# A change to a kernel

A Trainium2 kernel in raw Bass. Each change is traced through the code before it is run; then its result is given, and at the end why.

## The inputs

From the reference program:

~~~python
kernel_name = 'mk_gnn_resnorm_d2_gnn_r64_b9f274'
~~~

The reference program's inputs, by name, type and shape:

~~~text
x: float32 [100000, 128]
src: int32 [25000]
dst: int32 [25000]
edge_attr_3: float32 [25000, 3]
L0_gnn_W1: float32 [128, 131]
L0_gnn_b1: float32 [128]
L0_gnn_W2: float32 [128, 256]
L1_gnn_Wq: float32 [3, 128, 128]
L1_gnn_bq: float32 [3, 128]
L1_gnn_Wk: float32 [3, 128, 128]
L1_gnn_bk: float32 [3, 128]
L1_gnn_Wv: float32 [3, 128, 128]
L1_gnn_bv: float32 [3, 128]
L1_gnn_Ws: float32 [3, 128, 128]
L1_gnn_bs: float32 [3, 128]
~~~

## The kernel

This version passes the check below. Parts that the changes do not touch are left out, as marked.

~~~python
import numpy as np
import concourse.bass as bass
from concourse import mybir
from concourse.alu_op_type import AluOpType as ALU
from contextlib import ExitStack
FP32 = mybir.dt.float32
BF16 = mybir.dt.bfloat16
I32 = mybir.dt.int32
U8 = mybir.dt.uint8
ACT = mybir.ActivationFunctionType
N_NODES, N_EDGES, D = 100000, 25000, 128
P = 128
J = 4
T = P * J
NT = -(-N_EDGES // T)
NC = NT * J
NS = NC * P
HC = NC // 2
LAYERS = 3
DENSE_TILES = -(-N_NODES // T)
UNROLL = 4
FIRST = -UNROLL
SPLIT = 96
SKIP_AT = LAYERS * (D + 1)
LAST_AT = SKIP_AT + LAYERS * D
NBIAS = LAST_AT + D
BIG = 1.0e30
EPS = 1e-5
SKIP = 1.0e6
def iterations_end(last):
    return UNROLL * -(-(NT + last + 1) // UNROLL)
MAP_LAST, SRC_LAST, DST_LAST, A_LAST, B_LAST = 0, 7, 7, 4, 7
A_EVERY = 4
FIRSTM_AT = (1, 3, 5, 7, NT, NT + 1, NT + 3, NT + 5)
DST_NODES_UNTIL = 48
MAP_NODES = FIRST
SRC_NODES = MAP_NODES + iterations_end(MAP_LAST) - FIRST
DST_NODES = SRC_NODES + iterations_end(SRC_LAST) - FIRST
A_NODES = [DST_NODES + DST_NODES_UNTIL - FIRST + l * (iterations_end(A_LAST) - FIRST) // A_EVERY for l in range(LAYERS)]
def gnn_program(nc, x, xsrc_idx, xdst_idx, slot_ids, dst_pad, wT, w1a, w1b, w2a, w2b,
                wqT, wkT, bq, wv, bv, ws, bs, bs_col, out):
    ctx = ExitStack()
    with ctx:
        def sb(name, shape, dt=FP32):
            return ctx.enter_context(nc.sbuf_tensor(name, shape, dt))
        def pb(name, shape=(P, 512), dt=FP32):
            return ctx.enter_context(nc.psum_tensor(name, list(shape), dt))
        def sem(name):
            return ctx.enter_context(nc.semaphore(name))
        U = [nc.dram_tensor(f"u{l}", (2 * NS, D), FP32).ap() for l in range(LAYERS)]
        msg_d = nc.dram_tensor("msg_d", (NS, D), FP32).ap()
        hs_d = nc.dram_tensor("hs_d", (NS, D), FP32).ap()
        skip_d = nc.dram_tensor("skip_d", (NS, D), FP32).ap()
        map_d = nc.dram_tensor("map_d", (N_NODES, 1), FP32).ap()
        found_d = nc.dram_tensor("found_d", (NT, P, J), FP32).ap()
        srcslot_d = nc.dram_tensor("srcslot_d", (NT, P, J), I32).ap()
        scat_d = nc.dram_tensor("scat_d", (NT, P, J), I32).ap()
        ord_d = nc.dram_tensor("ord_d", (1, NS), U8).ap()
        ident = sb("ident", [P, P])
        one = sb("one", [1, P])
        w1a_s, w2a_s, w2b_s = sb("w1a_s", [P, D]), sb("w2a_s", [P, D]), sb("w2b_s", [P, D])
# ... lines 62 to 82 left out
        xr = sb("xr", [P, 4, J, D])
        xT = sb("xT", [P, 2, T])
        yb = sb("yb", [P, 2, J, D])
# ... lines 86 to 120 left out
        lg = sb("lg", [P, 2, J])
        junk = sb("junk", [P, J, D + 1])
        estat = sb("estat", [P, J, 6])
        emv = sb("emv", [P, 2, J, 2])
        ers, eri, ebias = sb("ers", [P, J]), sb("eri", [P, 2, J]), sb("ebias", [P, 2, J])
        bank = [pb(f"bank{k}") for k in range(8)]
        s_w, s_b, s_seg, s_mapset, s_id, s_iota = (sem(n) for n in ("s_w", "s_b", "s_seg", "s_mapset", "s_id", "s_iota"))
        skip_in = [sem(f"skip_in{k}") for k in range(4)]
        x_in = [sem(f"x_in{k}") for k in range(4)]
        o_out = [sem(f"o_out{k}") for k in range(2)]
        dA, dB, dC, dD, dE, dF = (sem(f"pe_d{n}") for n in "ABCDEF")
        xT_r, x1T_r, h1T_r, h2T_r = (sem(n) for n in ("xT_r", "x1T_r", "h1T_r", "h2T_r"))
        cN = sem("cN")
        sqN, oN = sem("sqN"), sem("oN")
        KN, KT = 6, 4
        Z, Y, X1 = 1, 2, 5
        block = ctx.enter_context(nc.Block())
        def pipeline(eng, step, last, nodes_from=None, every=1, nodes_until=None, back=10):
            end, block = iterations_end(last), UNROLL * every
            def node_at(i):
                if nodes_from is None or i % every or (nodes_until is not None and i >= nodes_until):
                    return None
                return nodes_from + (i - FIRST) // every
            def stages(i):
                edge = [0 <= i - s < NT for s in range(-2, back + 1)]
                n = node_at(i - i % every)
                return edge + [n is not None and 0 <= n - s < DENSE_TILES for s in range(-3, 11)]
            def run(i, known, turn=0):
                n = node_at(known)
                if n is None:
                    node = (0, 0, lambda s: False)
                else:
                    node = (turn * UNROLL + n if known is not i else n, n % UNROLL, lambda s: 0 <= n - s < DENSE_TILES)
                step(i, known % UNROLL, lambda s: 0 <= known - s < NT, node)
            i = FIRST
            while i < end:
                blocks = 0
                while i + block * (blocks + 1) <= end and all(
                        stages(k) == stages(i) for k in range(i + block * blocks, i + block * (blocks + 1))):
                    blocks += 1
                if blocks > 1:
                    with eng.Fori(0, blocks) as r:
                        for k in range(i, i + block):
                            run(r * block + k, k, r)
                    i += block * blocks
                else:
                    for k in range(i, i + UNROLL):
                        run(k, k)
                    i += UNROLL
        def settle(eng):
            eng.sem_inc(s_passed, 1)
        def after(eng, chain, n):
            if not (isinstance(n, int) and n <= 0):
                eng.wait_ge(chain, n)
        def count(base, t, k=1):
            return t * k + (base + k)
        def slot_count(base, t, u, ring, by=16):
            return (t - u) * (by // ring) + (base + by)
        def node_slots(ring, u):
            return 16 * len(range(u, DENSE_TILES, ring))
        def in_slot(ring, u, phases, by=16):
            return by * phases * len(range(u, NT, ring))
        def bias_rows(at, n, copies):
            return biases[:, at:at + n].unsqueeze(1).broadcast_to([SPLIT, copies, n])
        def node_row(t):
            return t * T if not isinstance(t, int) else min(t * T, N_NODES - T)
        def rows_of(a, r0):
            return a[bass.ds(r0, T), :].rearrange("(p j) f -> p j f", p=P)
        def step_at(i, step):
            return i * KN + (step - KN)
        def node_load(sp, i, u, on):
            if on(-2):
                t, k = i + 2, (u + 2) % 4
                if not isinstance(t, int) or t >= 4:
                    sp.wait_ge(cN, step_at(t - 3, Y))
                sp.dma_start(xr[:, k], rows_of(x, node_row(t))).then_inc(x_in[k], 16)
        def node_store(sp, i, u, on):
            if on(9):
                t, k = i - 9, (u - 9) % 2
                sp.wait_ge(oN, count(0, t))
                if isinstance(t, int) and t == DENSE_TILES - 1:
                    sp.wait_ge(o_out[1 - k], node_slots(2, 1 - k))
                sp.dma_start(rows_of(out, node_row(t)), ob[:, k]).then_inc(o_out[k], 16)
        def node_pe(pe, i, u, on):
            if on(0):
                t, k = i, u % 4
                pe.wait_ge(x_in[k], slot_count(0, t, k, 4))
                if on(5):
                    pe.wait_ge(h1T_r, count(0, i - 5))
                elif on(1):
                    pe.wait_ge(xT_r, count(0, i - 1))
                for j in range(J):
                    mm = nc.tensor.transpose(bank[0][:, j * P:(j + 1) * P], xr[:, k, j, :], ident[:, :])
                mm.then_inc(dA, 1)
            if on(6):
                t, k = i - 6, (u - 6) % 2
                pe.wait_ge(h2T_r, count(0, t))
                pe.wait_ge(x1T_r, count(0, min(i - 4, DENSE_TILES - 1) if isinstance(i, int) else i - 4))
                if on(7) and not on(4):
                    pe.wait_ge(cN, step_at(i - 1, Z))
                nc.tensor.matmul(bank[2][:, :].rearrange("p (j f) -> p j f", j=J), parts[:, :],
                                 bias_rows(LAST_AT, D, J), start=True, stop=False)
                for j in range(J):
                    mm = nc.tensor.matmul(bank[2][:, j * P:(j + 1) * P], h2T[:, k, j * P:(j + 1) * P], ws_s[:, 2, :],
                                          start=False, stop=j == J - 1)
                mm.then_inc(dF, 1)
            if on(1):
                t, k = i - 1, (u - 1) % 2
                pe.wait_ge(xT_r, count(0, t))
                if on(6):
                    pe.wait_ge(h2T_r, count(0, i - 6))
                elif on(2):
                    pe.wait_ge(cN, step_at(i - 1, Y))
                for j in range(J):
                    mm = nc.tensor.matmul(bank[1][:, j * P:(j + 1) * P], xT[:, k, j * P:(j + 1) * P], w2a_s[:, :],
                                          start=True, stop=True)
                mm.then_inc(dB, 1)
            if on(4):
                t, k = i - 4, u % 2
                pe.wait_ge(x1T_r, count(0, t))
                pe.wait_ge(xT_r, count(0, min(i, DENSE_TILES - 1) if isinstance(i, int) else i))
                if on(5) and not on(0):
                    pe.wait_ge(h1T_r, count(0, t - 1))
                nc.tensor.matmul(bank[0][:, :], ws_s[:, 0, :], x1T[:, k, :], start=True, stop=True).then_inc(dD, 1)
            if on(3):
                t, k = i - 3, (u - 3) % 4
                pe.wait_ge(cN, step_at(t + 2, X1))
                if on(6):
                    pe.wait_ge(cN, step_at(i, Z))
                elif on(4):
                    pe.wait_ge(x1T_r, count(0, i - 4))
                for j in range(J):
                    mm = nc.tensor.transpose(bank[2][:, j * P:(j + 1) * P], x1[:, k, j, :], ident[:, :])
                mm.then_inc(dC, 1)
            if on(5):
                t, k = i - 5, (u - 5) % 2
                pe.wait_ge(h1T_r, count(0, t))
                pe.wait_ge(cN, step_at(min(i, DENSE_TILES) if isinstance(i, int) else i, Y))
                if on(6) and not on(1):
                    pe.wait_ge(h2T_r, count(0, t - 1))
                nc.tensor.matmul(bank[1][:, :], ws_s[:, 1, :], h1T[:, k, :], start=True, stop=True).then_inc(dE, 1)
        def node_x(act, i, u, on):
            if on(0):
                t, k = i, u % 2
                act.wait_ge(dA, count(0, t))
                if on(2):
                    act.wait_ge(dB, count(0, t - 2))
                nc.scalar.activation(xT[:, k, :], bank[0][:, :], ACT.Copy).then_inc(xT_r, 1)
        def node_act(act, i, u, on):
            if on(2) or on(7):
                act.wait_ge(cN, step_at(i, 0))
                root(mv[:, (u - 1) % 2, before(on), :, 1], rs[:, before(on)], sqN)
            if on(4):
                t, k = i - 4, u % 2
# ... lines 275 to 284 left out
            if on(5):
                t, k = i - 5, (u - 5) % 2
                act.wait_ge(dE, count(0, t))
                if on(7):
                    act.wait_ge(dF, count(0, t - 2))
                nc.scalar.activation(h2T[:, k, :], bank[1][:, :], ACT.Relu, bias=bscol_s[:, 1:2]).then_inc(h2T_r, 1)
        def node_out(act, i, u, on):
            if on(8):
                t, k = i - 8, u % 2
                act.wait_ge(cN, step_at(i - 1, 5))
                if on(10):
                    act.wait_ge(o_out[k], slot_count(0, t - 2, k, 2))
                for j in range(J):
                    op = nc.scalar.activation(ob[:, k, j, :], zb[:, u % 4, j, :], ACT.Identity,
                                              scale=ri[:, u % 4, 0, j:j + 1], bias=fbias[:, u % 4, j:j + 1])
                op.then_inc(oN, 1)
        def passed(dve, chain, at):
            after(dve, chain, at)
            dve.sem_inc(chain, 1)
        def sums(dve, rows, chain, at):
            after(dve, chain, at)
            for src, st in rows:
                for j in range(J):
                    op = nc.vector.bn_stats(st[:, j, :], src[:, j, :])
            op.then_inc(chain, 1)
        def means(dve, rows, chain, at):
            dve.wait_ge(chain, at)
            settle(dve)
            for st, m in rows:
                for j in range(J):
                    op = nc.vector.bn_aggr(m[:, j, :], st[:, j, :])
            op.then_inc(chain, 1)
        def root(variance, r, done):
            nc.scalar.activation(r, variance, ACT.Sqrt, bias=eps_s[:, 0:1]).then_inc(done, 1)
        def minus_mean(out, m, inv):
            return nc.vector.scalar_tensor_tensor(out, m[:, :, 0], -1.0, inv, ALU.mult, ALU.mult)
        def before(on):
            return slice(0 if on(7) else 1, 2 if on(2) else 1)
        def has_sums(on):
            return on(1) or on(6)
        def had_sums(on):
            return on(2) or on(7)
        def node_zy(dve, i, u, on):
            if not (has_sums(on) or had_sums(on)):
                return
            at = step_at(i, 0)
            after(dve, cN, at - 1)
            if on(6):
                dve.wait_ge(dF, count(0, i - 6))
                if on(10):
                    dve.wait_ge(oN, count(0, i - 10))
                nc.vector.tensor_tensor(zb[:, (u - 6) % 4], bank[2][:, :].rearrange("p (j f) -> p j f", j=J),
                                        x1[:, (u - 6) % 4], ALU.add).then_inc(cN, 1)
            else:
                passed(dve, cN, at)
            if on(1):
                dve.wait_ge(dB, count(0, i - 1))
                nc.vector.scalar_tensor_tensor(yb[:, (u - 1) % 2], bank[1][:, :].rearrange("p (j f) -> p j f", j=J), 0.0,
                                               xr[:, (u - 1) % 4], ALU.max, ALU.add).then_inc(cN, 1)
            else:
                passed(dve, cN, at + 1)
        def node_inv(dve, i, u, on):
            at = step_at(i, 0)
            if had_sums(on):
                dve.wait_ge(sqN, count(0, i - 2))
                nc.vector.reciprocal(ri[:, (u - 7) % 4, before(on)], rs[:, before(on)]).then_inc(cN, 1)
            elif has_sums(on):
                passed(dve, cN, at + 2)
        def node_sums(dve, i, u, on):
            at = step_at(i, 0)
            if has_sums(on):
                sums(dve, [(zb[:, (u - 6) % 4], stat[:, 0])] * on(6) + [(yb[:, (u - 1) % 2], stat[:, 1])] * on(1), cN, at + 2)
            elif had_sums(on):
                passed(dve, cN, at + 3)
        def node_norm(dve, i, u, on):
            at, r = step_at(i, 0), (u - 1) % 2
            if had_sums(on):
                dve.wait_ge(cN, at + 3)
                if on(7):
                    op = minus_mean(fbias[:, (u - 7) % 4], mv[:, r, 0], ri[:, (u - 7) % 4, 0])
                if on(2):
                    for j in range(J):
                        op = nc.vector.tensor_scalar(x1[:, (u - 2) % 4, j, :], yb[:, u % 2, j, :], mv[:, r, 1, j, 0:1],
                                                     ri[:, (u - 7) % 4, 1, j:j + 1], ALU.subtract, ALU.mult)
                op.then_inc(cN, 1)
            elif has_sums(on):
                passed(dve, cN, at + 4)
        def node_means(dve, i, u, on):
            at, r = step_at(i, 0), u % 2
            if has_sums(on):
                means(dve, [(stat[:, 0], mv[:, r, 0])] * on(6) + [(stat[:, 1], mv[:, r, 1])] * on(1), cN, at + 4)
            elif had_sums(on):
                passed(dve, cN, at + 5)
        def edge_inv(dve, s, k, i, u, on, chain, at, roots):
            if on(s + 1):
                dve.wait_ge(e_sq, count(roots, i - s - 1))
                nc.vector.reciprocal(eri[:, (u - s - 1) % 2], ers[:, :]).then_inc(chain, 1)
            elif on(s):
                passed(dve, chain, at + k)
        def edge_sums(dve, s, k, i, u, on, chain, at, src):
            if on(s):
                sums(dve, [(src, estat)], chain, at + k)
            elif on(s + 1):
                passed(dve, chain, at + k + 1)
        def edge_means(dve, s, k, i, u, on, chain, at):
            if on(s):
                means(dve, [(estat, emv[:, (u - s) % 2])], chain, at + k + 2)
            elif on(s + 1):
                passed(dve, chain, at + k + 3)
        def edge_minus_mean(dve, s, k, i, u, on, chain, at):
            r = (u - s - 1) % 2
            if on(s + 1):
                dve.wait_ge(chain, at + k + 1)
                minus_mean(ebias[:, r], emv[:, r], eri[:, r]).then_inc(chain, 1)
            elif on(s):
                passed(dve, chain, at + k + 2)
        def edge_rows(a, t, base=0):
            return a[bass.ds(t * T + base, T), :].rearrange("(j p) f -> p j f", p=P)
# ... lines 403 to 425 left out
        bi_in = [sem(f"bi_in{k}") for k in range(4)]
        s_tail, s_row, s_crow, s_col, s_chain = (sem(n) for n in ("s_tail", "s_row", "s_crow", "s_col", "s_chain"))
        s_lt, s_exp, s_al, s_at, s_arg = (sem(n) for n in ("s_lt", "s_exp", "s_al", "s_at", "s_arg"))
        s_p0, s_p1, s_p2, s_ordout, s_ordin, s_scout = (sem(n) for n in ("s_p0", "s_p1", "s_p2", "s_ordout", "s_ordin", "s_scout"))
        s_prep, s_fixi, s_fixg, s_fixw, s_fd, s_fc, s_fo, s_wt = (sem(n) for n in (
            "s_prep", "s_fixi", "s_fixg", "s_fixw", "s_fd", "s_fc", "s_fo", "s_wt"))
        s_fin = [sem(f"s_fin{k}") for k in range(2)]
        s_vl = sem("s_vl")
        s_passed = sem("s_passed")
        e_sq = sem("e_sq")
        e_o = sem("e_o")
        a_k = sem("a_k")
        def chunk_rows(v):
            return v.rearrange("p (j f) -> p j f", j=J)
        def wait_all(eng, pairs):
            for s, n in pairs:
                eng.wait_ge(s, n)
        node_end = [(o_out[k], node_slots(2, k)) for k in range(2)]
        prep_end = [(s_w, 160), (s_p0, 2), (s_ordin, 16), (s_scout, 16), (s_mapset, 16)]
        map_end = [(m_out[k], in_slot(4, k, 1, 64)) for k in range(4)]
        src_end = [(q[k], in_slot(2, k, 1)) for q in S_out for k in range(2)] + [(s_prep, len(FIRSTM_AT))]
        dst_end = [(q[k], in_slot(2, k, 1)) for q in (t_out, f_out) for k in range(2)]
        def nodes_seen(l):
            if l == LAYERS - 1:
                return node_end
            n = A_NODES[l + 1]
            return ([(q, min(n - s, DENSE_TILES)) for q, s in ((xT_r, 0), (x1T_r, 3), (h1T_r, 4), (h2T_r, 5), (oN, 8))]
                    + [(cN, min(n - 1, DENSE_TILES + 6) * KN)])
        def a_end(l):
            return ([(ah_out[k], in_slot(4, k, l + 1)) for k in range(4)]
                    + [(as_out[k], in_slot(2, k, l + 1)) for k in range(2)]
                    + [(a_v[0], 5 * NT * (l + 1))] + nodes_seen(l))
        def b_end(l):
            return ([(b_out[k], in_slot(2, k, l + 1)) for k in range(2)] + [(b_v[1], 4 * NT * (l + 1))]
                    if l < LAYERS - 1 else [])
        def select(t, k, weight, done, chunks=range(J)):
            for j in chunks:
                cols = bass.ds(t * T + j * P, P)
                c = bass.ds(t * J + j, 1)
                if weight is None:
                    op = nc.vector.tensor_scalar(sel[:, k, j, :], ordrow[:, cols], ordcol[:, c], None, ALU.is_equal)
                else:
                    op = nc.vector.tensor_scalar(sel[:, k, j, :], ordrow[:, cols], ordcol[:, c], weight[:, c],
                                                 ALU.is_equal, ALU.mult)
            if j == J - 1:
                op.then_inc(done, 1)
        def carry(dve, t, k, j, ps, chain, at):
            after(dve, chain, at + j)
            before = g1T[:, k, j * P - 1:j * P] if j else g1T[:, 1 - k, T - 1:T]
            if isinstance(t, int) and t == 0 and j == 0:
                before = zcol[:, :]
            nc.vector.scalar_tensor_tensor(g1T[:, k, j * P:(j + 1) * P], firstm[:, bass.ds(t * T + j * P, P)],
                                           before, ps[:, j * P:(j + 1) * P], ALU.mult, ALU.add).then_inc(chain, 1)
        def over_chunks_dve(dve, q, kind, a, b, o):
            rev = kind == "back"
# ... lines 481 to 483 left out
            def within(initial):
                for k in range(2):
                    w = slice(None, None, -1) if rev else slice(None)
                    op = nc.vector.tensor_tensor_scan(o[:, k, w], a[:, k, w], b[:, k, w],
                                                      incol[:, k:k + 1] if initial is None else initial, *ops)
                return op
            within(first).then_inc(s_tail, 1)
            nc.vector.memset(crow[:, NC:NC + 1] if rev else crow[:, 0:1], first).then_inc(s_chain, 1)
            dve.wait_ge(s_row, q + 1)
            ends = bank[6][0:1, 0:NC]
# ... lines 494 to 497 left out
            dve.wait_ge(s_col, q + 1)
            nc.vector.tensor_copy(incol[:, :], bank[7][0:HC, 0:2]).then_inc(s_chain, 1)
            dve.wait_ge(s_chain, 3 * q + 2)
            within(None).then_inc(s_chain, 1)
            dve.wait_ge(s_chain, 3 * q + 3)
        def over_chunks_pe(pe, q, kind, o):
            rev = kind == "back"
# ... lines 505 to 512 left out
            pe.wait_ge(s_crow, q + 1)
            pe.wait_ge(s_chain, 3 * q + 1)
            f = 1 if rev else 0
            for k in range(2):
# ... lines 517 to 519 left out
        def ends_view(shift):
            return bass.AP(dst_pad.tensor, shift, [[P, HC], [HC * P, 2], [1, P]])
# ... lines 522 to 525 left out
        def _(sp):
            for a, b in ((w1a_s, w1a), (w1b_s, w1b), (w2a_s, w2a), (w2b_s, w2b)):
                sp.dma_start(a[:, :], b).then_inc(s_w, 16)
            for a, b in ((ws_s, ws), (wv_s, wv), (wqT_s, wqT), (wkT_s, wkT)):
                sp.dma_start(a[:, :, :], b).then_inc(s_w, 16)
            sp.dma_start(bq_s[:, :], bq).then_inc(s_w, 16)
            sp.dma_start(bscol_s[:, :], bs_col).then_inc(s_w, 16)
            for a, shift in ((dp, 0), (di, 1), (dn, 2)):
                sp.dma_start(a[:, :, :], ends_view(shift)).then_inc(s_seg, 16)
# ... lines 535 to 537 left out
            sp.dma_start(bias_rest[:, 0:LAYERS * D], bass.AP(bv.tensor, 0, [[0, SPLIT], [1, LAYERS * D]])).then_inc(s_b, 16)
            sp.wait_ge(s_p0, 1)
            sp.dma_start(map_d.rearrange("(p n) o -> p (n o)", p=125), minus[0:125, :]).then_inc(s_mapset, 16)
            sp.wait_ge(s_p1, 1)
            sp.dma_start(bass.AP(ord_d.tensor, 0, [[P, HC], [HC * P, 2], [1, P]]), ordb[:, :, :]).then_inc(s_ordout, 16)
            sp.wait_ge(s_ordout, 16)
            sp.dma_start(ordrow[:, :], bass.AP(ord_d.tensor, 0, [[0, P], [1, NS]])).then_inc(s_ordin, 16)
            sp.wait_ge(s_p2, 1)
            sp.dma_start(scat_d.rearrange("t p j -> p t j"),
                         idx_all[:, :].rearrange("p (t j) -> p t j", j=J)).then_inc(s_scout, 16)
            wait_all(sp, prep_end)
            def map_step(i, u, on, node):
                node_load(sp, *node)
                if on(-2):
                    t, k = i + 2, (u + 2) % 4
                    if not isinstance(t, int) or t >= 4:
                        sp.wait_ge(m_out[k], slot_count(0, t - 4, k, 4, 64))
                        settle(sp)
                    sp.dma_start(gi[:, k, :], scat_d[bass.ds(t, 1)].rearrange("o p j -> p (o j)")).then_inc(i_in[k], 16)
                    sp.dma_start(slotv[:, k, :], slot_ids[bass.ds(t, 1)].rearrange("o p j -> p (o j)")).then_inc(i_in[k], 16)
                node_store(sp, *node)
            pipeline(sp, map_step, MAP_LAST, MAP_NODES)
            wait_all(sp, map_end)
            def src_step(i, u, on, node):
                node_load(sp, *node)
                if on(-2):
                    t, k = i + 2, (u + 2) % 4
                    if not isinstance(t, int) or t >= 4:
                        sp.wait_ge(g_in[k], slot_count(0, t - 4, k, 4, 64))
                        settle(sp)
                    sp.dma_start(gi[:, k, :], xsrc_idx[bass.ds(t, 1)].rearrange("o p j -> p (o j)")).then_inc(
                        i_in[k], 16)
                if on(0):
                    t, k = i, u % 2
                    if on(2):
                        sp.wait_ge(s_e[1], count(0, t - 2))
                        settle(sp)
                    sp.dma_start(wt[:, k, :], wT[:, bass.ds(t * T, T)]).then_inc(w_in[k], 16)
                if on(2):
                    t, k = i - 2, u % 2
                    sp.wait_ge(s_a[1], count(0, t))
                    settle(sp)
                    sp.dma_start(edge_rows(msg_d, t), mrow[:, k]).then_inc(S_out[0][k], 16)
                if on(3):
                    t, k = i - 3, (u - 3) % 2
                    sp.wait_ge(s_v[0], (i - 2) * 5 + 4)
                    settle(sp)
                    sp.dma_start(edge_rows(U[0], t, NS), e1[:, k]).then_inc(S_out[1][k], 16)
                if on(6):
                    t, k = i - 6, u % 2
                    sp.wait_ge(s_a[4], count(0, t))
                    settle(sp)
                    sp.dma_start(edge_rows(U[1], t, NS), r1[:, k]).then_inc(S_out[2][k], 16)
                if on(7):
                    t, k = i - 7, (u - 7) % 2
                    sp.wait_ge(s_a[6], count(0, t))
                    settle(sp)
                    sp.dma_start(edge_rows(U[2], t, NS), r2[:, k]).then_inc(S_out[3][k], 16)
                node_store(sp, *node)
# ... lines 597 to 632 left out
            def fix(l):
                sp.wait_ge(s_fixg, 32 * (l + 1))
                for k in range(2):
                    sp.dma_start(bass.AP(U[l].tensor, (k * HC * P + P - 1) * D, [[P * D, HC], [1, D]]),
                                 fixrow[:, k, :]).then_inc(s_fixw, 16)
                sp.wait_ge(s_fixw, 32 * (l + 1))
# ... lines 639 to 697 left out
        def _(gp):
# ... lines 699 to 706 left out
            gp.wait_ge(s_id, 5)
            wait_all(gp, prep_end)
            def map_step(i, u, on, node):
                if on(-1):
                    t, k = i + 1, (u + 1) % 4
                    gp.wait_ge(i_in[k], slot_count(0, t, k, 4, 32))
                    settle(gp)
                    for j in range(J):
                        gp.indirect_dma_start(map_d, bass.IndirectOffsetOnAxis(gi[:, k, j:j + 1], 0), slotv[:, k, j:j + 1],
                                              None, bounds_check=N_NODES - 1, oob_is_err=False).then_inc(m_out[k], 16)
            pipeline(gp, map_step, MAP_LAST, MAP_NODES)
            wait_all(gp, map_end)
            def src_step(i, u, on, node):
                if isinstance(i, int) and i in FIRSTM_AT:
                    n = FIRSTM_AT.index(i) * NS // len(FIRSTM_AT)
                    piece = slice(n, n + NS // len(FIRSTM_AT))
                    nc.gpsimd.tensor_scalar(firstm[:, piece], ordrow[:, piece], 0.0, None, ALU.is_equal).then_inc(s_prep, 1)
                if on(-1):
                    t, k = i + 1, (u + 1) % 4
                    gp.wait_ge(i_in[k], slot_count(in_slot(4, k, 1, 32), t, k, 4, 16))
                    if not isinstance(t, int) or t >= 4:
                        gp.wait_ge(s_e[0], count(0, t - 4))
                        gp.wait_ge(s_v[0], (t - 4) * 5 + 1)
                        settle(gp)
                    for j in range(J):
                        gp.indirect_dma_start(er[:, k, j, 0:D], None, x, bass.IndirectOffsetOnAxis(gi[:, k, j:j + 1], 0)
                                              ).then_inc(g_in[k], 16)
# ... lines 734 to 759 left out
                def a_step(i, u, on, node, l=l):
                    if on(0):
                        t, k = i, u % 4
                        gp.wait_ge(ai_in[k], slot_count(in_slot(4, k, l), t, k, 4))
                        if not isinstance(t, int) or t >= 4:
                            gp.wait_ge(a_v[0], count(l * NT * 5, t - 4, 5))
                            gp.wait_ge(ah_out[k], slot_count(in_slot(4, k, l), t - 4, k, 4))
                            settle(gp)
                        for j in range(J):
                            gp.indirect_dma_start(er[:, k, j, 0:D], None, U[l],
                                                  bass.IndirectOffsetOnAxis(gi[:, k, j:j + 1], 0)).then_inc(ag_in[k], 16)
# ... lines 771 to 774 left out
            def out_step(i, u, on, node):
                if on(7):
                    t, k = i - 7, (u - 7) % 4
                    k2 = (u - 7) % 2
                    gp.wait_ge(bi_in[k], slot_count(0, t, k, 4))
                    gp.wait_ge(e_o, count(NT, t))
                    settle(gp)
                    for j in range(J):
                        gp.indirect_dma_start(out, bass.IndirectOffsetOnAxis(gi[:, k, j:j + 1], 0), e1[:, k2, j, :],
                                              None, bounds_check=N_NODES - 1, oob_is_err=False).then_inc(s_fin[k2], 16)
# ... lines 785 to 787 left out
        def _(pe):
            pe.wait_ge(s_id, 5)
            pe.wait_ge(s_w, 160)
            pe.wait_ge(s_p0, 2)
            for l in range(LAYERS):
                nc.tensor.matmul(bank[l][:, 0:D + 1], wqT_s[:, l, :], wkT_s[:, l, :], start=True, stop=True)
# ... lines 794 to 807 left out
            over_chunks_pe(pe, 0, "back", va)
            wait_all(pe, prep_end)
            pipeline(pe, lambda i, u, on, node: node_pe(pe, *node), MAP_LAST, MAP_NODES)
            wait_all(pe, map_end)
            def src_step(i, u, on, node):
                if on(0):
                    k = u % 4
                    pe.wait_ge(g_in[k], slot_count(0, i, k, 4, 64))
                    if on(6):
                        pe.wait_ge(s_a[4], count(0, i - 6))
                    elif on(1):
                        pe.wait_ge(s_a[0], count(0, i - 1))
                    for j in range(J):
                        mm = nc.tensor.transpose(bank[3][:, j * P:(j + 1) * P], er[:, k, j, 0:D], ident[:, :])
                    mm.then_inc(s_e[0], 1)
                node_pe(pe, *node)
                if on(1):
                    t, k = i - 1, (u - 1) % 2
                    pe.wait_ge(s_a[0], count(0, t))
                    pe.wait_ge(w_in[k], slot_count(0, t, k, 2))
                    if on(6):
                        pe.wait_ge(s_a[5], count(0, i - 6))
                    elif on(2):
                        pe.wait_ge(s_a[1], count(0, i - 2))
                    for j in range(J):
                        c = slice(j * P, (j + 1) * P)
                        nc.tensor.matmul(bank[4][:, c], eT[:, k, c], w1a_s[:, :], start=True, stop=False)
                        mm = nc.tensor.matmul(bank[4][:, c], wt[:, k, c], w1b_s[:, :], start=False, stop=True)
                    mm.then_inc(s_e[1], 1)
                    if on(7):
                        pe.wait_ge(s_a[6], count(0, i - 7))
                    elif on(2):
                        pe.wait_ge(s_v[0], (i - 2) * 5 + 1)
                    for j in range(J):
                        c = slice(j * P, (j + 1) * P)
                        mm = nc.tensor.matmul(bank[5][:, c], eT[:, k, c], w2a_s[:, :], start=True, stop=True)
                    mm.then_inc(s_e[2], 1)
                if on(3):
# ... lines 846 to 852 left out
                if on(4):
                    t, k = i - 4, u % 2
                    pe.wait_ge(s_a[2], count(0, t))
                    if on(5):
                        pe.wait_ge(s_a[3], count(0, t - 1))
                    nc.tensor.matmul(bank[7][:, :], ws_s[:, 0, :], e1T[:, k, :], start=True, stop=True).then_inc(s_e[4], 1)
                if on(5):
                    t, k = i - 5, (u - 5) % 2
                    pe.wait_ge(s_a[3], count(0, t))
                    pe.wait_ge(s_a[0], count(0, min(i, NT - 1) if isinstance(i, int) else i))
                    if on(6) and not on(0):
                        pe.wait_ge(s_a[4], count(0, t - 1))
                    for j in range(J):
                        mm = nc.tensor.transpose(bank[3][:, j * P:(j + 1) * P], g1T[:, k, j * P:(j + 1) * P], ident[:, :])
                    mm.then_inc(s_e[5], 1)
                    pe.wait_ge(s_a[1], count(0, min(i - 1, NT - 1) if isinstance(i, int) else i - 1))
                    if on(6) and not on(1):
                        pe.wait_ge(s_a[5], count(0, t - 1))
                    nc.tensor.matmul(bank[4][:, :], ws_s[:, 1, :], g1T[:, k, :], start=True, stop=True).then_inc(s_e[6], 1)
                if on(6):
                    t, k = i - 6, u % 2
                    pe.wait_ge(s_a[5], count(0, t))
                    pe.wait_ge(s_v[0], (min(i - 1, NT - 1) if isinstance(i, int) else i - 1) * 5 + 1)
                    if on(7) and not on(1):
                        pe.wait_ge(s_a[6], count(0, t - 1))
# ... lines 878 to 992 left out
        def _(act):
            def edge_out(k, y):
                for j in range(J):
                    op = nc.scalar.activation(e1[:, k, j, :], y[:, j, :], ACT.Identity,
                                              scale=eri[:, k, j:j + 1], bias=ebias[:, k, j:j + 1])
                op.then_inc(e_o, 1)
            wait_all(act, prep_end)
            def map_step(i, u, on, node):
                node_x(act, *node)
                node_act(act, *node)
                node_out(act, *node)
            pipeline(act, map_step, MAP_LAST, MAP_NODES)
            wait_all(act, map_end)
            def src_step(i, u, on, node):
                if on(0):
                    act.wait_ge(s_e[0], count(0, i))
                    if on(2):
                        act.wait_ge(s_e[2], count(0, i - 2))
                    nc.scalar.activation(eT[:, u % 2, :], bank[3][:, :], ACT.Copy).then_inc(s_a[0], 1)
                node_x(act, *node)
                node_act(act, *node)
                if on(2):
                    act.wait_ge(s_v[0], (i - 1) * 5)
                    root(emv[:, u % 2, :, 1], ers[:, :], e_sq)
                if on(1):
                    t, k = i - 1, (u - 1) % 2
                    act.wait_ge(s_e[1], count(0, t))
                    if on(3):
                        act.wait_ge(S_out[0][k], slot_count(0, t - 2, k, 2))
                    nc.scalar.activation(mrow[:, k], chunk_rows(bank[4][:, :]), ACT.Relu).then_inc(s_a[1], 1)
                if on(3):
                    t, k = i - 3, (u - 3) % 2
                    act.wait_ge(s_e[3], count(0, t))
                    if on(5):
                        act.wait_ge(s_e[4], count(0, t - 2))
                    nc.scalar.activation(e1T[:, k, :], bank[6][:, :], ACT.Copy).then_inc(s_a[2], 1)
                if on(4):
                    t, k = i - 4, u % 2
                    act.wait_ge(s_e[4], count(0, t))
                    if on(6):
                        act.wait_ge(s_e[6], count(0, t - 2))
                    nc.scalar.activation(g1T[:, k, :], bank[7][:, :], ACT.Relu, bias=bscol_s[:, 0:1]).then_inc(s_a[3], 1)
                if on(5):
                    t, k = i - 5, (u - 5) % 2
                    act.wait_ge(s_e[5], count(0, t))
                    if on(7):
                        act.wait_ge(S_out[2][k], slot_count(0, t - 2, k, 2))
                    nc.scalar.activation(r1[:, k], chunk_rows(bank[3][:, :]), ACT.Copy).then_inc(s_a[4], 1)
                    act.wait_ge(s_e[6], count(0, t))
                    if on(7):
                        act.wait_ge(s_e[7], count(0, t - 2))
                    nc.scalar.activation(g2T[:, k, :], bank[4][:, :], ACT.Relu, bias=bscol_s[:, 1:2]).then_inc(s_a[5], 1)
                if on(6):
                    t, k = i - 6, u % 2
                    act.wait_ge(s_e[7], count(0, t))
                    if on(8):
                        act.wait_ge(S_out[3][k], slot_count(0, t - 2, k, 2))
                    nc.scalar.activation(r2[:, k], chunk_rows(bank[5][:, :]), ACT.Copy).then_inc(s_a[6], 1)
                node_out(act, *node)
# ... lines 1052 to 1096 left out
                def b_step(i, u, on, node, l=l, b0=b0):
                    if on(4):
                        t, k = i - 4, u % 2
                        act.wait_ge(b_e[1], count(b0, t))
                        if on(6):
                            act.wait_ge(b_out[k], slot_count(in_slot(2, k, l), t - 2, k, 2))
                        nc.scalar.activation(e1[:, k], chunk_rows(bank[2 + u % 4][:, :]), ACT.Relu).then_inc(b_a, 1)
# ... lines 1104 to 1125 left out
        def _(dve):
            steps = [1]
            def link(op):
                steps[0] += 1
                op.then_inc(s_vl, 1)
                dve.wait_ge(s_vl, steps[0])
            nc.vector.memset(eps_s[:, :], EPS)
            nc.vector.memset(minus[:, :], -1.0).then_inc(s_p0, 1)
            nc.vector.memset(parts[:, :], 0.0).then_inc(s_vl, 1)
            dve.wait_ge(s_vl, 1)
            for k in range(0, SPLIT, 32):
                nc.vector.memset(parts[k:k + 1, :], 1.0)
            dve.wait_ge(s_w, 160)
            dve.wait_ge(s_p0, 1)
            for l in range(LAYERS):
                op = nc.vector.tensor_scalar(bq_wide[:, l * SPLIT:(l + 1) * SPLIT], minus[:, 0:SPLIT], 0.0, bq_s[:, l:l + 1],
                                             ALU.mult, ALU.add)
            op.then_inc(s_p0, 1)
            dve.wait_ge(s_seg, 64)
            link(nc.vector.tensor_tensor(va[:, :, :], di[:, :, :], dp[:, :, :], ALU.not_equal))
# ... lines 1146 to 1179 left out
            link(nc.vector.tensor_copy(nolast_row[:, :], bank[6][0:1, NC:2 * NC]))
            link(nc.vector.tensor_scalar(nb_row[:, :], nostart_row[:, :], -1.0, BIG, ALU.add, ALU.mult))
            dve.wait_ge(s_iota, 1)
            link(nc.vector.tensor_copy(vd[:, :, :], slot_i[:, :, :]))
            nc.vector.tensor_tensor(vc[:, :, :], vd[:, :, :], last[:, :, :], ALU.mult).then_inc(s_fixi, 1)
            dve.wait_ge(s_fixi, 1)
            over_chunks_dve(dve, 0, "back", notlast, vc, va)
            link(nc.vector.tensor_copy(fixidx[:, :], va[:, :, P - 1]))
            wait_all(dve, prep_end)
            def map_step(i, u, on, node):
                for part in (node_zy, node_inv, node_sums, node_norm, node_means):
                    part(dve, *node)
            pipeline(dve, map_step, MAP_LAST, MAP_NODES)
            wait_all(dve, map_end)
            def src_step(i, u, on, node):
                chain, at = s_v[0], (i - 1) * 5
                node_zy(dve, *node)
                if on(1):
                    after(dve, chain, at - 1)
                    dve.wait_ge(s_e[2], count(0, i - 1))
                    nc.vector.scalar_tensor_tensor(ey[:, (u - 1) % 2], chunk_rows(bank[5][:, :]), 0.0,
                                                   er[:, (u - 1) % 4, :, 0:D], ALU.max, ALU.add).then_inc(chain, 1)
                elif on(2):
                    passed(dve, chain, at)
                node_inv(dve, *node)
                edge_inv(dve, 1, 1, i, u, on, chain, at, 0)
                node_sums(dve, *node)
                edge_sums(dve, 1, 1, i, u, on, chain, at, ey[:, (u - 1) % 2])
                node_norm(dve, *node)
                if on(2):
                    t, k = i - 2, u % 2
                    dve.wait_ge(chain, at + 2)
                    if on(4):
                        dve.wait_ge(S_out[1][k], slot_count(0, t - 2, k, 2))
                        dve.wait_ge(s_e[3], count(0, t - 2))
                    for j in range(J):
                        op = nc.vector.tensor_scalar(e1[:, k, j, :], ey[:, k, j, :], emv[:, k, j, 0:1], eri[:, k, j:j + 1],
                                                     ALU.subtract, ALU.mult)
                    op.then_inc(chain, 1)
                elif on(1):
                    passed(dve, chain, at + 3)
                node_means(dve, *node)
                edge_means(dve, 1, 1, i, u, on, chain, at)
            pipeline(dve, src_step, SRC_LAST, SRC_NODES)
            wait_all(dve, src_end)
            def dst_step(i, u, on, node):
                chain, at = t_v[2], (i - 4) * 5
                def add_carry(j):
                    if on(2):
                        carry(dve, i - 2, u % 2, j, bank[4 + 2 * (u % 2)], t_v[1], (i - 2) * 4)
# ... lines 1230 to 1240 left out
                if on(4):
                    after(dve, chain, at - 1)
                    nc.vector.scalar_tensor_tensor(ey[:, u % 4], chunk_rows(bank[5][:, :]), 0.0, er[:, (u - 4) % 4, :, 0:D],
                                                   ALU.max, ALU.add).then_inc(chain, 1)
                elif on(5):
                    passed(dve, chain, at)
# ... lines 1247 to 1260 left out
            dve.wait_ge(s_fd, 16)
            nc.vector.tensor_scalar(alpha_c[:, :], slot_all[:, :], float(NS + 1), None, ALU.add).then_inc(s_fc, 1)
            dve.wait_ge(s_fc, 1)
            nc.vector.scalar_tensor_tensor(alpha_c[:, :], logit_c[:, :], 0.0, alpha_c[:, :], ALU.is_lt, ALU.mult).then_inc(s_fc, 1)
            dve.wait_ge(s_fc, 2)
            nc.vector.tensor_tensor(idx_all[:, :], alpha_c[:, :], logit_c[:, :], ALU.add).then_inc(s_fc, 1)
            dve.wait_ge(s_fc, 3)
            for l in range(LAYERS):
                b0 = l * NT
                def a_step(i, u, on, node, l=l, b0=b0):
# ... lines 1271 to 1293 left out
                    if l == LAYERS - 1 and on(3):
                        dve.wait_ge(a_e[2], count(b0, t))
                        dve.wait_ge(skip_in[k4], slot_count(in_slot(4, k4, LAYERS - 1), t, k4, 4))
                        if on(5):
                            dve.wait_ge(as_out[k], slot_count(in_slot(2, k, l), t - 2, k, 2))
                        nc.vector.tensor_tensor(mrow[:, k], chunk_rows(bank[6][:, :]), ey[:, k4], ALU.add).then_inc(a_k, 1)
                pipeline(dve, a_step, A_LAST, A_NODES[l], A_EVERY, back=6)
                wait_all(dve, a_end(l))
# ... lines 1302 to 1320 left out
                    def add_carry(j):
                        if on(2):
                            carry(dve, i - 2, u % 2, j, bank[u % 2], b_v[1], (i - 2) * 4 + b0 * 4)
# ... lines 1324 to 1340 left out
def kernel(**inputs):
# ... lines 1342 to 1347 left out
    def tiles(v):
        return _np.ascontiguousarray(v.reshape(NT, J, P).transpose(0, 2, 1))
# ... lines 1350 to 1375 left out
    for name, a in arrays.items():
        a = _np.ascontiguousarray(a)
        given[f"in_{name}"] = a
        args[name] = nc.dram_tensor(f"in_{name}", a.shape, _mybir.dt.from_np(a.dtype), kind="ExternalInput").ap()
    args["out"] = nc.dram_tensor("out_rows", (N_NODES, D), _mybir.dt.float32, kind="ExternalOutput").ap()
# ... lines 1381 to 1383 left out
~~~

## The check

Each version is built for the chip and then run in the instruction-level simulator with its race detector on. The run must end, and the outputs must be finite and agree with the reference within bounds. A version can fail by a data race, a semaphore race, a deadlock, NaN or inf, wrong values, a read of memory that it has not written, or a refusal by the build. The simulator fills memory that was never written with NaN and refuses most reads of bytes that still belong to an earlier tile.

## Change 1, to the kernel above

~~~diff
--- before.py
+++ after.py
@@ -133,7 +133,7 @@
         cN = sem("cN")
         sqN, oN = sem("sqN"), sem("oN")
         KN, KT = 6, 4
-        Z, Y, X1 = 1, 2, 5
+        Y, Z, X1 = 1, 2, 5
         block = ctx.enter_context(nc.Block())
         def pipeline(eng, step, last, nodes_from=None, every=1, nodes_until=None, back=10):
             end, block = iterations_end(last), UNROLL * every
@@ -201,7 +201,7 @@
                 if isinstance(t, int) and t == DENSE_TILES - 1:
                     sp.wait_ge(o_out[1 - k], node_slots(2, 1 - k))
                 sp.dma_start(rows_of(out, node_row(t)), ob[:, k]).then_inc(o_out[k], 16)
-        def node_pe(pe, i, u, on):
+        def node_pe(pe, i, u, on, y_bank=7):
             if on(0):
                 t, k = i, u % 4
                 pe.wait_ge(x_in[k], slot_count(0, t, k, 4))
@@ -212,6 +212,17 @@
                 for j in range(J):
                     mm = nc.tensor.transpose(bank[0][:, j * P:(j + 1) * P], xr[:, k, j, :], ident[:, :])
                 mm.then_inc(dA, 1)
+            if on(1):
+                t, k = i - 1, (u - 1) % 2
+                pe.wait_ge(xT_r, count(0, t))
+                if on(6) and y_bank == 1:
+                    pe.wait_ge(h2T_r, count(0, i - 6))
+                if on(2):
+                    pe.wait_ge(cN, step_at(i - 1, Y))
+                for j in range(J):
+                    mm = nc.tensor.matmul(bank[y_bank][:, j * P:(j + 1) * P], xT[:, k, j * P:(j + 1) * P], w2a_s[:, :],
+                                          start=True, stop=True)
+                mm.then_inc(dB, 1)
             if on(6):
                 t, k = i - 6, (u - 6) % 2
                 pe.wait_ge(h2T_r, count(0, t))
@@ -224,17 +235,6 @@
                     mm = nc.tensor.matmul(bank[2][:, j * P:(j + 1) * P], h2T[:, k, j * P:(j + 1) * P], ws_s[:, 2, :],
                                           start=False, stop=j == J - 1)
                 mm.then_inc(dF, 1)
-            if on(1):
-                t, k = i - 1, (u - 1) % 2
-                pe.wait_ge(xT_r, count(0, t))
-                if on(6):
-                    pe.wait_ge(h2T_r, count(0, i - 6))
-                elif on(2):
-                    pe.wait_ge(cN, step_at(i - 1, Y))
-                for j in range(J):
-                    mm = nc.tensor.matmul(bank[1][:, j * P:(j + 1) * P], xT[:, k, j * P:(j + 1) * P], w2a_s[:, :],
-                                          start=True, stop=True)
-                mm.then_inc(dB, 1)
             if on(4):
                 t, k = i - 4, u % 2
                 pe.wait_ge(x1T_r, count(0, t))
@@ -256,7 +256,7 @@
                 t, k = i - 5, (u - 5) % 2
                 pe.wait_ge(h1T_r, count(0, t))
                 pe.wait_ge(cN, step_at(min(i, DENSE_TILES) if isinstance(i, int) else i, Y))
-                if on(6) and not on(1):
+                if on(6):
                     pe.wait_ge(h2T_r, count(0, t - 1))
                 nc.tensor.matmul(bank[1][:, :], ws_s[:, 1, :], h1T[:, k, :], start=True, stop=True).then_inc(dE, 1)
         def node_x(act, i, u, on):
@@ -324,23 +324,23 @@
             return on(1) or on(6)
         def had_sums(on):
             return on(2) or on(7)
-        def node_zy(dve, i, u, on):
+        def node_zy(dve, i, u, on, y_bank=7):
             if not (has_sums(on) or had_sums(on)):
                 return
             at = step_at(i, 0)
             after(dve, cN, at - 1)
+            if on(1):
+                dve.wait_ge(dB, count(0, i - 1))
+                nc.vector.scalar_tensor_tensor(yb[:, (u - 1) % 2], bank[y_bank][:, :].rearrange("p (j f) -> p j f", j=J), 0.0,
+                                               xr[:, (u - 1) % 4], ALU.max, ALU.add).then_inc(cN, 1)
+            else:
+                passed(dve, cN, at)
             if on(6):
                 dve.wait_ge(dF, count(0, i - 6))
                 if on(10):
                     dve.wait_ge(oN, count(0, i - 10))
                 nc.vector.tensor_tensor(zb[:, (u - 6) % 4], bank[2][:, :].rearrange("p (j f) -> p j f", j=J),
                                         x1[:, (u - 6) % 4], ALU.add).then_inc(cN, 1)
-            else:
-                passed(dve, cN, at)
-            if on(1):
-                dve.wait_ge(dB, count(0, i - 1))
-                nc.vector.scalar_tensor_tensor(yb[:, (u - 1) % 2], bank[1][:, :].rearrange("p (j f) -> p j f", j=J), 0.0,
-                                               xr[:, (u - 1) % 4], ALU.max, ALU.add).then_inc(cN, 1)
             else:
                 passed(dve, cN, at + 1)
         def node_inv(dve, i, u, on):
@@ -441,7 +441,7 @@
             for s, n in pairs:
                 eng.wait_ge(s, n)
         node_end = [(o_out[k], node_slots(2, k)) for k in range(2)]
-        prep_end = [(s_w, 160), (s_p0, 2), (s_ordin, 16), (s_scout, 16), (s_mapset, 16)]
+        prep_end = [(s_w, 160), (s_chain, 3), (s_p0, 2), (s_ordin, 16), (s_scout, 16), (s_mapset, 16)]
         map_end = [(m_out[k], in_slot(4, k, 1, 64)) for k in range(4)]
         src_end = [(q[k], in_slot(2, k, 1)) for q in S_out for k in range(2)] + [(s_prep, len(FIRSTM_AT))]
         dst_end = [(q[k], in_slot(2, k, 1)) for q in (t_out, f_out) for k in range(2)]
@@ -820,7 +820,7 @@
                     for j in range(J):
                         mm = nc.tensor.transpose(bank[3][:, j * P:(j + 1) * P], er[:, k, j, 0:D], ident[:, :])
                     mm.then_inc(s_e[0], 1)
-                node_pe(pe, *node)
+                node_pe(pe, *node, y_bank=1)
                 if on(1):
                     t, k = i - 1, (u - 1) % 2
                     pe.wait_ge(s_a[0], count(0, t))
@@ -1193,7 +1193,7 @@
             wait_all(dve, map_end)
             def src_step(i, u, on, node):
                 chain, at = s_v[0], (i - 1) * 5
-                node_zy(dve, *node)
+                node_zy(dve, *node, y_bank=1)
                 if on(1):
                     after(dve, chain, at - 1)
                     dve.wait_ge(s_e[2], count(0, i - 1))
~~~

### Trace

1. The diff, hunk by hunk.
 - `Y, Z, X1 = 1, 2, 5`: swaps two positions in each six-step turn of `cN`.
 - `node_pe(..., y_bank=7)`: the w2a matmul (done by `dB`) moves ahead of the `dF` group and goes to `bank[y_bank]`. Its `h2T_r` wait is kept only for `y_bank == 1`, and its `cN` wait is no longer an `elif`.
 - `dE` matmul on bank 1: the `h2T_r` wait loses `and not on(1)`.
 - `node_zy(..., y_bank=7)`: `yb` is now computed before `zb`, with `passed` positions swapped.
 - `prep_end`: gains `(s_chain, 3)`.
 - `src_step` on PE and DVE passes `y_bank=1`.

2. Constants: NT = 49, DENSE_TILES = 196. Map runs i = -4..51, so n = -4..51. Src has n = 52..115 and dst n = 116..167. The A layers start at 168, 183 and 198, with 15 turns each, ending at n = 212. The switches of bank are therefore 51→52 (7 to 1) and 115→116 (1 to 7).

3. The chain. Does every turn still add six, in order? At n = 1, `at` = 0: Y's tensor op raises `cN` to 1. With `on(6)` false, `passed(dve, cN, at + 1)` waits for 1 and adds the second. At n = 6 the Y op makes 31 and the Z op makes 32. At n = 197, with `on(1)` false, `passed(dve, cN, at)` waits for 1176, then Z makes 1178. At n = 202 both are `passed` while `had_sums` holds. The next position, `node_inv`, still starts from `at + 2`. A `sem_inc` that the sequencer issues never overtakes an engine op, because each `passed` waits for the preceding value. Y and Z, both engine ops, are on one strict FIFO queue; the Trainium skill's PSUM page states that for VectorE.

4. Buffers of Y at its new place. It writes `yb[(u - 1) % 2]`, last read by `node_norm` of turn i-1 (tile i-3), which is position 5, value `at - 1`. The line `after(dve, cN, at - 1)` stands before it. The last `bn_stats` reader is position 4, earlier still. Z writes `zb[(u - 6) % 4]` after `oN` of tile i-10, unchanged, and reads `x1` of tile i-6, normalised at turn i-4. Neither relies on the removed order between Z and Y.

5. Users of the swapped names. `node_load` waits `step_at(t - 3, Y)` with t = i+2, which is Y of turn i-1, the reader of `xr` tile i-2 in the slot being refilled. At t = 4 that is `step_at(1, Y)` = 1, Y's own increment at n = 1. `dC` waits `step_at(i, Z)`: second position, after the `zb` read of bank 2. `dF` waits `step_at(i - 1, Z)` where `on(4)` is false. Where it is true, `x1T_r` of tile i-4 implies that `dC` of turn i-1 waited for Z of i-1 once Z was running. Bank 2 stays ordered.

6. Can the PE order deadlock? In turn i PE issues dA, dB, dF, dD, dC, dE. dB needs `xT_r` of tile i-1 and Y of turn i-1. DVE needs dB for Y, then dF for Z. dF needs `h2T_r` of i-6 and `x1T_r` of i-4, made by ACT in turn i-1 from dE and dC of that turn. dE asks for Y of turn i, which needs only dB. dC asks for Z of turn i, which needs dF, issued earlier. ACT's xT of tile i needs dA and dB of tile i-2. No edge points forward; DVE now waits for dB and then dF, the order in which PE issues them.

7. Bank 1 in map: dE now has it alone. At n = 6, tile 1's dE would overwrite tile 0's output; `if on(6): pe.wait_ge(h2T_r, count(0, t - 1))` waits for 1, after ACT's read. The first dE, at n = 5, comes after `prep_end`, later than the old first Y use of that bank.

8. Bank 7 at the start. The last printed preparation read is `nc.vector.tensor_copy(incol[:, :], bank[7][0:HC, 0:2])`, the second increment of `s_chain` for q = 0; `dve.wait_ge(s_chain, 3 * q + 3)` shows a total of three. The PE write at n = 1 comes after `(s_chain, 3)`. Could this wait hang an engine? DVE calls `over_chunks_dve(dve, 0, ...)` and PE `over_chunks_pe(pe, 0, ...)` before their `wait_all(..., prep_end)`, so nothing printed in that scan sits behind the wait. Later calls only raise the count, and `wait_ge` tolerates that.

9. Bank 7 in map: writing tile i-1 waits `step_at(i - 1, Y)`, the read of tile i-2. At n = 2 this asks for 1. It closes the single-buffer reuse.

10. Switch at n = 52. Y of tile 51 goes to bank 1 after `h2T_r` ≥ 47, ACT's read of tile 46 from n = 51, and `cN` ≥ 301, the last bank 7 read. The later dE of tile 47 waits `step_at(52, Y)` = 307, after the bank 1 read. Edge work first writes bank 7 at src i = 4, n = 60, long after PE passed 301. Within src, Y alternates with dE on bank 1 as before, with both directions waited for.

11. Switch at n = 116. The last edge write of bank 7 is tile 48 at i = 52; its ACT read raises `s_a[3]` to 49, and PE itself waits for that at i = 53 through `pe.wait_ge(s_a[3], count(0, t))`. Y of tile 115 then writes bank 7 safely. dE of tile 111 follows Y of turn 115, already waited for.

12. Leaving dst: at n = 167 dE waits `step_at(167, Y)`, so the bank 7 read of that turn is over before PE leaves dst. The last turns, n ≥ 197, have no Y matmul, and dE caps its wait at `min(i, DENSE_TILES)`, n = 196's Y, which exists.

13. PE's and DVE's `dst_step` and `a_step` are partly or wholly left out. Printed users in those phases are banks 4 and 6 for `carry`, bank 5 for `ey`, and bank 6 for `mrow`. No printed line there puts edge data in bank 7. How PE is ordered behind the scans before n = 183 and n = 198 is left out too.

14. The operands stay legal: a [128, 512] fp32 bank written by TensorE with `start=True`, and one PSUM input on VectorE. No new allocation is made.

15. The forecast is a pass. The riskiest access is the first Y write to bank 7 after the preparation scan, closed by `(s_chain, 3)`; next is the write at n = 116, closed by PE's own `s_a[3]` wait. The remaining risk is a use of bank 7 in the unprinted dst and A lines.

Verdict before the run: it passes the check (chance of passing: 79 in 100).

### Result

The version passed the check.

## Why change 1 passed

A near version failed with a data race:

~~~text
PsumBankConflict: PSUM bank conflict (core 0): PE WRITE(bank7) and the earlier DVE READ(bank7) both use PSUM bank 7, partitions 0-31, and nothing orders them: the earlier instruction is DVE instruction #51 and engine PE is only synchronized with DVE instructions through #50.
Prior Instruction I-22646 : DVE TensorCopy wait:S[s_col]>=1 out=[dt.float32@incol_set:[[2, 98], [1, 2]]] in=[dt.float32@bank7_set:[[512, 98], [1, 2]]]  update:S[s_chain]++1
[cut]
~~~

From that version to this one:

~~~diff
--- before.py
+++ after.py
@@ -442,5 +442,5 @@
                 eng.wait_ge(s, n)
         node_end = [(o_out[k], node_slots(2, k)) for k in range(2)]
-        prep_end = [(s_w, 160), (s_p0, 2), (s_ordin, 16), (s_scout, 16), (s_mapset, 16)]
+        prep_end = [(s_w, 160), (s_chain, 3), (s_p0, 2), (s_ordin, 16), (s_scout, 16), (s_mapset, 16)]
         map_end = [(m_out[k], in_slot(4, k, 1, 64)) for k in range(4)]
         src_end = [(q[k], in_slot(2, k, 1)) for q in S_out for k in range(2)] + [(s_prep, len(FIRSTM_AT))]
~~~

The easiest place to break was the first map write of `bank[y_bank]` with `y_bank=7`, because the preparation scan uses bank 7 too: `nc.vector.tensor_copy(incol[:, :], bank[7][0:HC, 0:2])` reads it on DVE. That copy makes the second increment of `s_chain` in scan 0; the memset before it makes the first, and `within(None)` the third. `over_chunks_pe` waits in a printed line only for `3 * q + 1`, which is 1 for q = 0 and does not cover the copy.

With `(s_chain, 3)` in `prep_end`, PE meets `wait_all(pe, prep_end)` before its map `pipeline`, so the copy is complete before any Y matmul.

The near version differs in that entry alone. Its message names a PE write and a DVE `TensorCopy` with `wait:S[s_col]>=1`, input `bank7_set` and update `S[s_chain]++1`: this very copy, with PE synchronised through DVE #50 and the copy #51. The rule is in the message (two engines on one PSUM bank and quadrant need an order), and the Trainium skill's PSUM page states the same hazard for silicon. In the older kernel Y used bank 1, and the printed bank 7 writer after preparation, the edge `ws_s[:, 0, :]` matmul, came only in `src_step`.

The trace in hindsight. Step 8 decided it: it found the `incol` copy, counted three increments and closed the write with `(s_chain, 3)`.

Step 4 holds: the old order, Z before Y, is gone because the two ops swapped places, and neither op reads what the other writes (Y reads `bank[y_bank]` and `xr` and writes `yb`; Z reads `bank[2]` and `x1` and writes `zb`). `passed` or `after` still chains the turns.

Steps 3, 6, 7 and 9 recount correctly: 1176 is 196 × 6, and `step_at(1, Y)` is 1.

Step 13 rested on left-out lines of `dst_step` and `a_step`; the pass shows that the simulator found no conflict there. It settles nothing about the chip.

To carry over. When a matmul output moves to another PSUM bank, find the last access of that bank in the phase before, on every engine, and check that the writer is synchronized with that engine through that access, for example by waiting for a count that includes that access's own increment.
